# A change to a kernel

A Trainium2 kernel in Tile. Each change is traced through the code before it is run; then its result is given, and at the end why.

## The inputs

From the reference program:

~~~python
kernel_name = 'mk_sandwich_d2_jaxref_r4_e142e5'
~~~

The reference program's inputs, by name, type and shape:

~~~text
L0_attn_x: float32 [4, 1024, 256]
L0_attn_Wq: float32 [256, 256]
L0_attn_Wk: float32 [256, 256]
L0_attn_Wv: float32 [256, 256]
L0_attn_proj: float32 [256, 64]
L0_ffn_gate_w: float32 [8, 256]
L0_ffn_w_gate: float32 [8, 256, 352]
L0_ffn_w_up: float32 [8, 256, 352]
L0_ffn_w_down: float32 [8, 352, 256]
L0_ffn_sw_gate: float32 [256, 704]
L0_ffn_sw_up: float32 [256, 704]
L0_ffn_sw_down: float32 [704, 256]
L1_attn_Wq: float32 [256, 1024]
L1_attn_Wk: float32 [256, 1024]
L1_attn_Wv: float32 [256, 1024]
L1_attn_Wo: float32 [1024, 256]
L1_ffn_ln1_g: float32 [256]
L1_ffn_ln1_b: float32 [256]
L1_ffn_Wqkv: float32 [256, 768]
L1_ffn_Wproj: float32 [256, 256]
L1_ffn_ln2_g: float32 [256]
L1_ffn_ln2_b: float32 [256]
L1_ffn_Wgate: float32 [256, 8]
L1_ffn_W1: float32 [8, 256, 1024]
L1_ffn_b1: float32 [8, 1024]
L1_ffn_W2: float32 [8, 1024, 256]
L1_ffn_b2: float32 [8, 256]
~~~

## The kernel

This version passes the check below. Parts that the changes do not touch are left out, as marked.

~~~python
import math
from contextlib import ExitStack
import concourse.bass as bass
import concourse.tile as tile
from concourse import mybir
from concourse._compat import with_exitstack
from concourse.masks import make_causal_mask, make_identity, make_upper_triangular
F32 = mybir.dt.float32
BF16 = mybir.dt.bfloat16
I32 = mybir.dt.int32
AF = mybir.ActivationFunctionType
ALU = mybir.AluOpType
ENGINES = {mybir.EngineType.PE, mybir.EngineType.DVE, mybir.EngineType.Activation}
AX = mybir.AxisListType
PSUM = bass.MemoryType.PSUM
DRAM = bass.MemoryType.DRAM
P = 128
D = 256
NC = D // P
B = 4
L = 1024
TPB = L // P
NT = B * TPB
EPS = 1e-5
PF = 64
E = 8
# ... lines 27 to 32 left out
CAP = 1024
SLOTS = E * CAP
ROWS = SLOTS + P
MASK = -(2.0**100)
def chunks(width):
    return [(i, min(P, width - i * P)) for i in range((width + P - 1) // P)]
class Ctx:
    def __init__(self, ctx, tc):
        self.tc, self.nc = tc, tc.nc
        nc = tc.nc
        self.const = ctx.enter_context(tc.tile_pool(name="const", bufs=1))
        self.small = ctx.enter_context(tc.tile_pool(name="small", bufs=3))
# ... lines 45 to 47 left out
        self.mask = self.const.tile([P, P], F32, name="causal")
        make_causal_mask(nc, self.mask, MASK)
        self.ident16 = self.const.tile([P, P], BF16, name="ident16")
        nc.vector.tensor_copy(self.ident16, self.ident)
        self.mask16 = self.const.tile([P, P], BF16, name="causal16")
        nc.vector.tensor_copy(self.mask16, self.mask)
# ... lines 54 to 61 left out
    def big(self, name):
        return self.psum.tile([P, 1024], F32, tag="big", name=name)
    def bank(self, name):
        return self.psum.tile([P, 512], F32, tag="bank", name=name, bufs=self.banks)
    def tr(self, name):
        if self.banks:
            return self.bank(name)
        return self.psum.tile([P, 512], F32, tag="tr", name=name)
    def acc(self, name):
        if self.banks:
            return self.bank(name)
        return self.psum.tile([P, 512], F32, tag="acc", name=name)
    def copy(self, out, in_):
        self.turn ^= 1
        if self.turn:
            self.nc.vector.tensor_copy(out, in_)
        else:
            self.nc.scalar.copy(out, in_)
# ... lines 80 to 88 stand in the diff
        nc.vector.tensor_scalar(ve[:, :n], mv[:, :n, 1], EPS, None, ALU.add)
        nc.gpsimd.tensor_tensor(rstd[:, :n], ve[:, :n], self.mhalf[:, :n], ALU.pow)
        return mv, rstd
    def normalise(self, out, in_, st, j):
        mv, rstd = st
        self.nc.vector.tensor_scalar(
            out, in_, mv[:, j, 0:1], rstd[:, j : j + 1], ALU.subtract, ALU.mult
        )
    def add_normalised(self, x, rows, pool):
        st = self.stats(rows)
        for j, row in enumerate(rows):
            t = pool.tile([P, D], F32, tag="lnout", name="lnout", bufs=3)
            self.normalise(t, row, st, j)
            self.nc.gpsimd.tensor_tensor(x[j], x[j], t, ALU.add)
    def transposed(self, out, rows, affine=None):
        nc = self.nc
        for c in range(NC):
            for j in range(0, len(rows), 4):
# ... lines 107 to 117 left out
                else:
                    g, b = affine
                    nc.vector.tensor_scalar(
                        to, ps[:, : n * P], g[:, c : c + 1], b[:, c : c + 1],
                        ALU.mult, ALU.add,
                    )
    def logits(self, ps, xT, gate, first, n):
        for j in range(n):
            for c in range(NC):
                self.nc.tensor.matmul(
                    ps[:, (first + j) * E : (first + j + 1) * E],
                    xT[:, c, j * P : (j + 1) * P],
# ... lines 130 to 133 left out
    def router(self, ps):
        lg = self.small.tile([P, TPB, E], F32, tag="lg", name="lg")
        self.nc.vector.tensor_copy(lg.rearrange("p a e -> p (a e)"), ps[:, : TPB * E])
        return self.softmax(lg)
    def softmax(self, lg):
        nc, small = self.nc, self.small
        m = small.tile([P, TPB], F32, tag="lgm", name="lgm")
        nc.vector.tensor_reduce(m, lg, AX.X, ALU.max)
        nc.vector.tensor_tensor(lg, lg, self.wide(m), ALU.subtract)
        sc = small.tile([P, TPB, E], F32, tag="sc", name="sc")
        nc.scalar.activation(sc, lg, AF.Exp)
        s = small.tile([P, TPB], F32, tag="lgs", name="lgs")
        nc.vector.tensor_reduce(s, sc, AX.X, ALU.add)
        nc.vector.reciprocal(s, s)
        nc.vector.tensor_tensor(sc, sc, self.wide(s), ALU.mult)
# ... lines 149 to 152 left out
    def top(self, sc):
        nc, small = self.nc, self.small
        m = small.tile([P, TPB], F32, tag="topm", name="topm")
        nc.vector.tensor_reduce(m, sc, AX.X, ALU.max)
        eq = small.tile([P, TPB, E], F32, tag="topeq", name="topeq")
        nc.vector.tensor_tensor(eq, sc, self.wide(m), ALU.is_equal)
        nc.vector.tensor_tensor(eq, eq, self.rev, ALU.mult)
        r = small.tile([P, TPB], F32, tag="topr", name="topr")
        nc.vector.tensor_reduce(r, eq, AX.X, ALU.max)
        oh = small.tile([P, TPB, E], F32, tag="oh", name="oh", bufs=6)
        nc.vector.tensor_tensor(oh, self.rev, self.wide(r), ALU.is_equal)
        return oh
    def top2(self, sc):
        first = self.top(sc)
        rest = self.small.tile([P, TPB, E], F32, tag="rest", name="rest")
        self.nc.vector.scalar_tensor_tensor(rest, first, -2.0, sc, ALU.mult, ALU.add)
# ... lines 169 to 177 left out
class LinearAttention:
    def __init__(self, k, pool, Wq, Wk, WvT, proj):
        nc = k.nc
        self.k, self.pool = k, pool
        wq = per_chunk(nc, pool, Wq, "l0_wq", tag="xn", bufs=2)
        wk = per_chunk(nc, pool, Wk, "l0_wk", tag="xn", bufs=2)
# ... lines 184 to 186 left out
        for w, name in ((wq, "l0_mq"), (wk, "l0_mk")):
# ... lines 188 to 199 left out
            self.m.append(m)
    def features(self, out, ps, n):
# ... lines 202 to 205 left out
        nc.scalar.activation(t, t, AF.Exp)
        nc.vector.scalar_tensor_tensor(out, ps, 0.0, t, ALU.max, ALU.add)
    def batch(self, x, b):
# ... lines 209 to 211 left out
        st = k.stats(rows)
        xn = pool.tile([P, TPB, D], F32, tag="xn", name="xn", bufs=2)
        for j in range(TPB):
            k.normalise(xn[:, j, :], rows[j], st, j)
        xT = pool.tile([P, NC, L], F32, tag="xT", name="xT", bufs=2)
        k.transposed(xT, [xn[:, j, :] for j in range(TPB)])
        qT = pool.tile([PF, L], F32, tag="qf", name="qf", bufs=1)
        ps = k.big("ps_q")
        for h in range(0, L, 512):
            for c in range(NC):
                nc.tensor.matmul(
                    ps[:PF, h : h + 512], mq[:, c, :], xT[:, c, h : h + 512],
                    start=(c == 0), stop=(c == NC - 1),
                )
        self.features(qT, ps[:PF, :], L)
        kf = pool.tile([P, TPB * PF], F32, tag="kf", name="kf", bufs=2)
        ps = k.acc("ps_k")
        for j in range(TPB):
            for c in range(NC):
                nc.tensor.matmul(
                    ps[:, j * PF : (j + 1) * PF], xT[:, c, j * P : (j + 1) * P], mk[:, c, :],
# ... lines 233 to 236 left out
        ps = k.acc("ps_kx")
        for c in range(NC):
            for j in range(TPB):
                nc.tensor.matmul(
                    ps[:, c * PF : (c + 1) * PF],
                    xn[:, j, c * P : (c + 1) * P],
# ... lines 243 to 248 left out
        ps = k.acc("ps_kv")
# ... lines 250 to 255 left out
        y = xn
        for j in range(TPB):
# ... lines 258 to 261 left out
            z = k.small.tile([P, 1], F32, tag="z", name="z")
            nc.vector.tensor_scalar(z, ps[:, D : D + 1], 1e-8, None, ALU.add)
            nc.vector.reciprocal(z, z)
            nc.scalar.activation(y[:, j, :], ps[:, :D], AF.Copy, scale=z)
        k.add_normalised(rows, [y[:, j, :] for j in range(TPB)], pool)
class SwigluMoe:
    GROUP = 4
    WIDE = 2 * P
    BLOCKS = 2 * NT * P // WIDE + E - 1
    FC = len(chunks(F2))
    KEPT = 2
    AHEAD = 3
    def __init__(self, k, ctx, gateT, w_gate, w_up, w_down, sw_gate, sw_up, sw_down):
# ... lines 275 to 279 left out
        dram = ctx.enter_context(tc.tile_pool(name="moe_slots", bufs=1, space=DRAM))
# ... lines 281 to 285 left out
        for h in range(0, FS, F2):
# ... lines 287 to 294 left out
            self.shared.append((g, u, d))
# ... lines 296 to 299 left out
        def numbers(name, shape, pattern, base=0, mult=0):
            i = pool.tile([P, *shape], I32, name=f"{name}_i")
            nc.gpsimd.iota(i, pattern=pattern, base=base, channel_multiplier=mult)
# ... lines 303 to 308 left out
        self.part = numbers("part", [1], [[0, 1]], mult=1)
        self.column = numbers("column", [P], [[1, P]])
        self.token = numbers("token", [NT], [[P, NT]], base=-n, mult=1)
        self.before = pool.tile([P, E, E], F32, name="moe_before")
# ... lines 313 to 320 left out
        self.xT = {}
# ... lines 322 to 330 left out
    def route(self, x, b):
        k, nc, pool = self.k, self.k.nc, self.pool
        at = slice(b * TPB, (b + 1) * TPB)
        rows = [x[:, b * TPB + j, :] for j in range(TPB)]
        st = k.stats(rows)
        xn = pool.tile([P, TPB, D], F32, tag="moe_xn", name="moe_xn", bufs=2)
        self.xT[b] = pool.tile([P, NC, L], F32, tag="moe_xT", name="moe_xT", bufs=self.KEPT)
        for j in range(TPB):
            k.normalise(
                xn[:, j, :].rearrange("p (c d) -> p c d", c=NC),
                rows[j].rearrange("p (d c) -> p c d", c=NC), st, j,
            )
        nc.scalar.dma_start(
            self.rows_in[b * L : (b + 1) * L, :].rearrange("(n p) d -> p n d", p=P), xn
        )
        k.transposed(self.xT[b], [xn[:, j, :] for j in range(TPB)])
        ps = k.tr("ps_logits")
        k.logits(ps, self.xT[b], self.gate, 0, TPB)
        sc = k.router(ps)
        first, second = k.top2(sc)
        mask = k.small.tile([P, TPB, E], F32, tag="mask", name="mask", bufs=2)
        nc.vector.tensor_tensor(mask, first, second, ALU.add)
        comb = k.small.tile([P, TPB, E], F32, tag="comb", name="comb", bufs=2)
        nc.vector.tensor_tensor(comb, mask, sc, ALU.mult)
        s = k.small.tile([P, TPB], F32, tag="combs", name="combs")
        nc.vector.tensor_reduce(s, comb, AX.X, ALU.add)
        nc.vector.tensor_scalar(s, s, 1e-20, None, ALU.add)
        nc.vector.reciprocal(s, s)
        nc.vector.tensor_tensor(comb, comb, k.wide(s), ALU.mult)
        nc.vector.tensor_scalar(comb, comb, ROUTE_SCALE, None, ALU.mult)
        m2 = mask.rearrange("p a e -> p (a e)")
        ps = k.tr("ps_count")
# ... lines 363 to 365 left out
        before = k.small.tile([P, TPB, E], F32, tag="before", name="before", bufs=2)
# ... lines 367 to 375 left out
        count = k.small.tile([P, TPB, E], F32, tag="count", name="count", bufs=2)
# ... lines 377 to 380 left out
        t = k.small.tile([P, TPB, E], F32, tag="pick", name="pick", bufs=2)
        for i, oh in enumerate((first, second)):
            nc.gpsimd.tensor_copy(self.hot[:, at, i, :], oh)
            for out, values in ((self.rank, count), (self.weight, comb)):
                nc.vector.tensor_tensor(t, values, oh, ALU.mult)
                nc.vector.tensor_reduce(out[:, at, i], t, AX.X, ALU.add)
    def place(self):
# ... lines 388 to 395 left out
        def summed(a):
            out = new(a.shape[1])
            nc.vector.tensor_reduce(out, a, AX.X, ALU.add)
# ... lines 399 to 405 left out
        end = summed(tt(new(E, E), self.before, rows(size, E), ALU.mult))
        past = tt(new(nb, E - 1), self.block, rows(end[:, : E - 1], nb), ALU.is_ge)
        expert = summed(past)
        for i, out in enumerate(self.rows):
            each, at = (F2, (i - 1) * P) if i else (P, 0)
            row = new(nb)
            nc.vector.tensor_scalar(row, expert, float(each), float(at), ALU.mult, ALU.add)
            nc.vector.tensor_scalar(out, row, self.part, None, ALU.add)
# ... lines 414 to 416 left out
        nc.vector.tensor_scalar(first, first, float(self.WIDE), None, ALU.mult)
        hot = self.hot.rearrange("p n i e -> p (n i) e")
        slot = summed(tt(new(2 * NT, E), hot, rows(first, 2 * NT), ALU.mult))
# ... lines 420 to 423 left out
        nc.vector.tensor_scalar(hi, slot, 1.0 / P, 0.5 / P - 0.5, ALU.mult, ALU.add)
        nc.vector.tensor_scalar(hi, hi, 1.5 * 2.0**23, None, ALU.add)
        nc.vector.tensor_scalar(hi, hi, -1.5 * 2.0**23, None, ALU.add)
        nc.vector.scalar_tensor_tensor(lo, hi, -float(P), slot, ALU.mult, ALU.add)
        m = self.src.shape[1]
        ps = k.acc("ps_src")
        for j in range(2 * NT):
# ... lines 431 to 433 left out
            nc.vector.tensor_scalar(
                b[:, :m], self.column[:, :m], hi[:, j : j + 1],
                self.token[:, j // 2 : j // 2 + 1], ALU.is_equal, ALU.mult,
# ... lines 437 to 439 left out
    def swiglu(self, xT, cols, wg, wu):
# ... lines 441 to 443 left out
        for f, n in chunks(F2):
            ps = k.big("ps_gu")
            for half, w in ((0, wg), (1, wu)):
                for c in range(NC):
                    nc.tensor.matmul(
                        ps[:n, half * 512 : half * 512 + W],
                        w[:, c, f * P : f * P + n],
                        xT[:, c, cols],
# ... lines 452 to 455 left out
            nc.vector.tensor_tensor(hT[:n, f, :W], sg[:n], ps[:n, 512 : 512 + W], ALU.mult)
# ... lines 457 to 459 left out
        ps = k.acc("ps_y")
# ... lines 461 to 468 left out
    def always(self, b):
        k, nc = self.k, self.k.nc
        for g0 in range(0, TPB, self.GROUP):
            for h, (wg, wu, wd) in enumerate(self.shared):
                hT = self.swiglu(self.xT[b], slice(g0 * P, (g0 + self.GROUP) * P), wg, wu)
# ... lines 474 to 481 left out
    def fetch(self, j):
# ... lines 483 to 489 left out
        for i, w in enumerate(self.w_in):
            t = pool.tile([P, NC, F2], F32, tag=f"moe_w{i}", name="moe_w", bufs=self.AHEAD)
            rows(t.rearrange("p c n -> p (c n)"), w, 0, P)
            got.append(t)
# ... lines 494 to 497 left out
    def chosen(self, j):
        k, nc, pool = self.k, self.k.nc, self.work
        at = slice(j * self.WIDE, (j + 1) * self.WIDE)
        wg, wu, wd = self.got.pop(j)
# ... lines 502 to 509 left out
        xT = self.pool.tile([P, NC, L], F32, tag="moe_xT", name="moe_xTb", bufs=self.KEPT)
        ps = k.tr("ps_xin")
# ... lines 512 to 517 left out
        k.copy(xT[:, :, : self.WIDE], ps.rearrange("p (c t) -> p c t", c=NC))
        hT = self.swiglu(xT, slice(0, self.WIDE), wg, wu)
        ps = self.down(hT, 0, wd)
        y = pool.tile([P, 2, D], F32, tag="moe_yb", name="moe_yb", bufs=2)
        k.copy(y.rearrange("p t d -> p (t d)"), ps)
        nc.scalar.dma_start(self.slots_out[at, :].rearrange("(s p) d -> p s d", p=P), y)
    def combine(self, x, b):
        k, nc, pool = self.k, self.k.nc, self.work
        for n0 in range(b * TPB, (b + 1) * TPB, self.GROUP):
            tiles = range(n0, n0 + self.GROUP)
            got = self.pool.tile([P, TPB, D], F32, tag="moe_xn", name="moe_got", bufs=2)
            for n in tiles:
                for i in range(2):
# ... lines 531 to 536 left out
                    nc.vector.scalar_tensor_tensor(
                        y, t, self.weight[:, n, i : i + 1], y, ALU.mult, ALU.add
                    )
            k.add_normalised([x[:, n, :] for n in tiles], [self.y[:, n, :] for n in tiles], pool)
    def run(self, x):
        with self.k.tc.tile_pool(name="moe_work", bufs=1) as pool:
            self.work, self.got = pool, {}
            self.place()
            for b in range(B - 2, B):
                self.always(b)
            for j in range(self.BLOCKS):
                self.chosen(j)
                if j + self.AHEAD < self.BLOCKS:
                    self.fetch(j + self.AHEAD)
            for b in range(B):
                self.combine(x, b)
class CausalAttention:
    NP = H3 // 2
    G = 4
    def __init__(self, k, pool, Wq, Wk, Wv, Wo):
        nc = k.nc
        self.k, self.pool = k, pool
        self.wq = per_chunk(nc, pool, Wq, "l1_wq")
        self.wk = per_chunk(nc, pool, Wk, "l1_wk")
# ... lines 561 to 574 stand in the diff
            for n, step in enumerate(steps):
                b, hp, i = step
# ... lines 577 to 601 stand in the diff
                ps[:, c * P : (c + 1) * P], self.xn[b][:, j, c * P : (c + 1) * P], k.ident
            )
        k.copy(
            self.xT[b][:, :, j * P : (j + 1) * P],
            ps[:, : NC * P].rearrange("p (c t) -> p c t", c=NC),
        )
    def project(self, b, hp, which):
        k, nc, pool, xT = self.k, self.k.nc, self.pool, self.xT[b]
        if which == 2:
            t = pool.tile([P, TPB, 2, HD3], F32, tag="v", name="v", bufs=2)
            for h in range(0, TPB, 4):
                ps = k.bank("ps_v")
                for j in range(4):
                    for c in range(NC):
                        nc.tensor.matmul(
                            ps[:, j * P : (j + 1) * P], xT[:, c, (h + j) * P : (h + j + 1) * P],
                            self.wv[:, c, hp * P : (hp + 1) * P],
                            start=(c == 0), stop=(c == NC - 1),
                        )
                k.copy(t[:, h : h + 4].rearrange("p j a d -> p (j a d)"), ps)
            self.v[b, hp] = t
            return
        w, name = ((self.wq, "qT"), (self.wk, "kT"))[which]
        t = pool.tile([P, L], F32, tag=name, name=name, bufs=2)
        for h in range(0, L, 512):
            ps = k.bank("ps_qk")
            for c in range(NC):
                nc.tensor.matmul(
                    ps, w[:, c, hp * P : (hp + 1) * P], xT[:, c, h : h + 512],
                    start=(c == 0), stop=(c == NC - 1),
                )
            if which == 0:
                nc.scalar.activation(t[:, h : h + 512], ps, AF.Copy, scale=1.0 / math.sqrt(HD3))
            else:
                nc.vector.tensor_copy(t[:, h : h + 512], ps)
        self.qk[b, hp] = (*self.qk.get((b, hp), ()), t)
    def scores(self, step):
        k, nc, pool = self.k, self.k.nc, self.pool
        b, hp, i = step
        qT, kT = self.qk[b, hp]
        n = (i + 1) * P
        parts, nms = [], []
        for c in range(0, n, 512):
            w = min(512, n - c)
            last = c + w == n
            ps = [k.bank("ps_s") for _ in range(2)]
            for a in range(2):
# ... lines 649 to 667 stand in the diff
            nm = k.small.tile([P, 2], F32, tag="nm3", name="nm", bufs=6)
            nc.vector.tensor_tensor(nm, nms[0], nms[1], ALU.min)
        if i % self.G == 0:
            self.sums[b, hp, i // self.G] = k.small.tile(
                [P, self.G, 2, i // self.G + 1], F32, tag=f"sums{i // self.G}", name="sums", bufs=2
# ... lines 673 to 682 stand in the diff
        self.eT[step] = []
        if i % self.G == self.G - 1:
            sums = self.sums.pop((b, hp, i // self.G))
            r = k.small.tile([P, self.G, 2], F32, tag="r3", name="r3", bufs=2)
            if i // self.G:
                nc.vector.tensor_tensor(r, sums[:, :, :, 0], sums[:, :, :, 1], ALU.add)
                nc.vector.reciprocal(r, r)
            else:
                nc.vector.reciprocal(r, sums[:, :, :, 0])
            wide = pool.tile([P, self.G, 2, HD3], F32, tag="rw", name="rw", bufs=1)
            nc.gpsimd.tensor_copy(wide, r.unsqueeze(3).to_broadcast([P, self.G, 2, HD3]))
            self.r[step] = wide
    def turn(self, step, half):
        k, nc, pool = self.k, self.k.nc, self.pool
        blocks = self.e[step]
        banks = [blocks[c : c + 4] for c in range(0, len(blocks), 4)]
        at = len(banks) // 2
        for some in banks[at:] if half else banks[:at]:
            pt = k.bank("ps_eT")
# ... lines 702 to 706 left out
        if half == 1 and step in self.r:
            wide = self.r.pop(step)
            pt = k.bank("ps_r")
            for j in range(self.G):
                nc.tensor.transpose(
                    pt[:, j * P : (j + 1) * P], wide[:, j].rearrange("p a d -> p (a d)"), k.ident
                )
            self.rT = pool.tile([P, self.G * P], F32, tag="rT", name="rT", bufs=2)
            nc.scalar.copy(self.rT, pt)
    def values(self, step):
        k, nc, pool = self.k, self.k.nc, self.pool
        b, hp, i = step
        del self.e[step]
        eT, v = self.eT.pop(step), self.v[b, hp]
        if i % self.G == 0:
            self.o = k.psum.tile([P, 512], F32, tag="o", name="ps_o", bufs=1)
        at = i % self.G * P
        for t in range(i + 1):
            for a in range(2):
                nc.tensor.matmul(
                    self.o[a * HD3 : (a + 1) * HD3, at : at + P], v[:, t, a, :],
                    eT[a * (i + 1) + t],
                    start=(t == 0), stop=(t == i),
                )
        if i % self.G == self.G - 1:
            if hp == 0 and i < self.G:
                self.oT[b] = pool.tile([P, self.NP, L], F32, tag="oT", name="oT", bufs=1)
            i0 = i + 1 - self.G
# ... lines 735 to 754 stand in the diff
    NG = H4 // PER
    VW = HD4 + 1
    LEAD = 12
    BUSY = {mybir.EngineType.PE, mybir.EngineType.DVE, mybir.EngineType.Activation,
            mybir.EngineType.Pool}
    def __init__(self, k, ctx, keep, w):
        nc, tc = k.nc, k.tc
        self.k = k
        self.keep = keep
        self.affine1 = self.pair_of(w["ln1_g"], w["ln1_b"], "ln1")
        self.affine2 = self.pair_of(w["ln2_g"], w["ln2_b"], "ln2")
        self.wgate = per_chunk(nc, keep, w["Wgate"], "wgate")
        self.dest = keep.tile([P, NT, 2], I32, name="dest")
        self.gates = keep.tile([P, NT, 2], F32, name="gates")
        dram = ctx.enter_context(tc.tile_pool(name="slots", bufs=1, space=DRAM))
        self.slots_in = dram.tile([ROWS, D], F32, name="slots_in")
        self.slots_out = dram.tile([ROWS, D], F32, name="slots_out")
        pool = self.pool = ctx.enter_context(tc.tile_pool(name="rope", bufs=1))
# ... lines 773 to 798 left out
        self.wide_mask = pool.tile([P, 512], F32, name="wide_mask")
        nc.vector.memset(self.wide_mask, 0.0)
        nc.vector.tensor_copy(self.wide_mask[:, 512 - P :], k.mask)
# ... lines 802 to 814 left out
        for j in range(2):
            v = pool.tile([P, TPB, H4 * self.VW + self.SLOT - self.VW], F32, name=f"v4_{j}")
            nc.gpsimd.memset(v, 1.0)
            self.values.append(v)
        self.kT, self.qT, self.norm, self.nms, self.os = {}, {}, {}, {}, {}
# ... lines 820 to 827 left out
    def pair_of(self, g, b, name):
        out = []
        for src, s in ((g, "g"), (b, "b")):
# ... lines 831 to 833 left out
            out.append(t)
        return out
    def bank(self, tag):
        if tag == "misc":
            self.turns += 1
            tag = self.spare[self.turns % len(self.spare)]
        bufs = {"max": 3, "exp": 3, "sums": 1, "misc": 1}[tag]
        return self.psum.tile([P, 512], F32, tag=tag, name=f"ps_{tag}", bufs=bufs)
    def new(self, shape, name, bufs):
        return self.pool.tile([P, *shape], F32, tag=name, name=name, bufs=bufs)
    def run(self, x):
        self.x = x
        blocks = [(b, h) for b in range(B) for h in range(TPB // 4)]
# ... lines 847 to 858 left out
        with self.k.tc.manual_schedule(engines=self.BUSY):
# ... lines 860 to 863 left out
            for n, (a, q, half) in enumerate(steps):
# ... lines 865 to 873 left out
                if q is not None:
# ... lines 875 to 881 left out
                    if half != 1 and len(behind) > 1:
                        self.values_b(*behind.pop(0))
                    for r, ps in parts_b:
                        self.exp_b(s, et, r, ps)
                    if half != 0:
                        behind.append((s, et))
# ... lines 888 to 895 left out
    class Task:
        def __init__(self, name, due, fn, bank, after, soonest):
            self.name, self.due, self.fn, self.bank = name, due, fn, bank
            self.after, self.soonest = after, soonest
    def queue(self, blocks, groups, sets_a, sets_b, at_a, at_b):
        self.tasks = {}
        first, last = {}, {}
        for n, s in enumerate(sets_a):
            first.setdefault(s[:3], at_a[n])
            last[s[:3]] = at_a[n]
# ... lines 906 to 909 left out
        def add(name, due, fn, *args, bank=True, after=(), soonest=-10**6):
            self.tasks[name] = self.Task(name, due, lambda: fn(*args), bank, after, soonest)
        def ago(name, order, n, back):
            return [(name, *order[n - back])] if n >= back else []
        tiles = [(b, 4 * h + j) for b, h in blocks for j in range(4)]
        pairs = [(b, i // 2) for b, i in tiles[::2]]
        free = [0, 0]
        for n, (b, i) in enumerate(tiles):
# ... lines 918 to 923 left out
            if j == 0:
# ... lines 925 to 928 left out
                add(("stats", b, h), d - 28, self.stats_of, b, h, bank=False,
                    after=ago("rows", tiles, n, 5))
            add(("rows", b, i), d - 16, self.rows_of, b, i, bank=False,
                after=[("stats", b, h), *ago("hT", pairs, n // 2, 2)])
            if j % 2:
                add(("hT", b, i // 2), d - 18, self.turn_rows, b, i // 2,
                    after=[("rows", b, i - 1), ("rows", b, i), *ago("qkv1", tiles, n, 4)])
            add(("qkv0", b, i), d - 10, self.qkv, b, i, 0,
                after=[("hT", b, i // 2), *ago("rotate", tiles, n, 2)])
            add(("qkv1", b, i), d - 9, self.qkv, b, i, 1, after=[("qkv0", b, i)])
            add(("rotate", b, i), d - 7, self.rotate, b, i, bank=False,
                after=[("qkv1", b, i), *ago("pads", tiles, n, 1)])
            add(("pads", b, i), d - 5, self.pads, b, i, bank=False,
                after=[("rotate", b, i), *ago("ready", tiles, n, 1)])
# ... lines 943 to 946 left out
        for n, bhg in enumerate(groups):
            s = last[bhg]
            add(("nms", *bhg), s + 1, self.gather, *bhg, bank=False,
# ... lines 950 to 952 left out
            add(("of", *bhg), s + 4, self.sums_of, *bhg, soonest=s + 2,
                after=ago("oT", pairs, n // 4 * 2 + 1, 2))
        for n, (b, u) in enumerate(pairs):
            h, j = divmod(u, 2)
            s = end[b, h] + 5 + 2 * j
            add(("oT", b, u), s + 1, self.turn_out, b, u,
                after=[("of", b, h, g) for g in range(self.NG)] + ago("proj", pairs, n, 2),
                soonest=s)
            add(("proj", b, u), s + 4, self.project, b, u, after=[("oT", b, u)], soonest=s + 2)
            for i in (2 * u, 2 * u + 1):
                add(("stats2", b, i), s + 6 + i % 2, self.stats2_of, b, i, bank=False,
                    after=[("proj", b, u)], soonest=s + 4)
            if j == 1:
                add(("rstd2", b, h), s + 8, self.rstd2_of, b, h, bank=False,
                    after=[("stats2", b, 4 * h + v) for v in range(4)], soonest=s + 5)
            s = end[b, h] + 15 + 4 * j
            for i in (2 * u, 2 * u + 1):
                sent = [("route", b - 1, "send", i)] if b else []
                add(("t2", b, i), s + 2 + i % 2, self.t2_of, b, i, bank=False,
# ... lines 972 to 977 left out
        for b in range(B):
# ... lines 979 to 981 left out
            for n, (name, part, bank) in enumerate(self.routing(b)):
                name = ("route", b, *name)
                add(name, e + 2 * n + 2, part, bank=bank, after=before, soonest=e + 2 * n)
# ... lines 985 to 998 left out
    def between(self, n):
        for bank in (True, False):
            can = [
                t for t in self.tasks.values()
                if t.bank == bank and t.soonest <= n and not any(a in self.tasks for a in t.after)
# ... lines 1004 to 1011 left out
    def open_a(self, s, r, tag):
        b, h, g, i, c, w = s
        ps = self.bank(tag)
        rows = slice(r * self.SLOT, (r + 1) * self.SLOT)
# ... lines 1016 to 1020 left out
    def max_a(self, s, r, ps):
# ... lines 1022 to 1026 left out
        if c + w == (i + 1) * P:
            nc.vector.tensor_tensor_reduce(
                out=own, in0=own, in1=self.wide_mask[:, 512 - w :], scale=-1.0,
                scalar=-MASK, op0=ALU.add, op1=ALU.min, accum_out=out,
            )
        else:
            nc.vector.tensor_reduce(out, own, AX.X, ALU.max, negate=True)
    def gather(self, b, h, g):
        nc = self.k.nc
        nm = self.nms.pop((b, h, g))
        own = self.mpad.rearrange("p (i r) d -> p i r d", i=4)[:, :, :, HD4]
        if h == 0:
            nc.vector.tensor_copy(own, nm[:, 0])
        else:
            nc.vector.tensor_tensor(own, nm[:, 0], nm[:, 1], ALU.min)
    def augment(self, b, h, g):
        nc = self.k.nc
        pt = self.bank("misc")
# ... lines 1045 to 1055 left out
    def open_b(self, s, r, tag):
        b, h, g, t = s
        off = max(0, t - 4 * h) * P
        rows = slice(r * self.SLOT, (r + 1) * self.SLOT)
        ps = self.bank(tag)[:, : 512 - off]
# ... lines 1061 to 1065 left out
    def exp_b(self, s, et, r, ps):
        self.k.nc.scalar.activation(et[:, r, 512 - ps.shape[1] :], ps, AF.Exp)
# ... lines 1068 to 1076 left out
    def values_b(self, s, et):
        b, h, g, t = s
        off = max(0, t - 4 * h) * P
        first, last = (self.keys_of(h)[n] for n in (0, -1))
        if t == first:
            self.sums = self.bank("sums")
        for r in range(self.PER):
            at = r * self.SLOT
            v0 = (g * self.PER + r) * self.VW
            self.k.nc.tensor.matmul(
                self.sums[at : at + self.SLOT, off:],
                self.values[b % 2][:, t, v0 : v0 + self.SLOT], et[:, r, off:],
                start=(t == first), stop=(t == last),
            )
        if t == last:
            o = self.os[b, h, g] = self.new([512], "os", 3)
            self.k.nc.scalar.copy(o, self.sums)
    def stats_of(self, b, h):
        nc = self.k.nc
        st = self.new([4, 6], "st4", 2)
        mv = self.new([4, 2], "mv4", 2)
        n = b * TPB + 4 * h
        for j in range(4):
            nc.vector.bn_stats(st[:, j, :], self.x[:, n + j, :])
            nc.vector.bn_aggr(mv[:, j, :], st[:, j, :])
        tt = nc.gpsimd.tensor_tensor
        t, r1, s1, r2, s2 = (self.new([4], f"ln4{c}", 2) for c in range(5))
        mean, var = mv[:, :, 0], mv[:, :, 1]
# ... lines 1105 to 1107 left out
        tt(t, var, r1, ALU.mult)
        tt(t, t, r1, ALU.mult)
        tt(t, t, self.eps, ALU.add)
        tt(r2, t, half, ALU.pow)
        tt(r2, r2, r1, ALU.mult)
        tt(t, mean, self.minus, ALU.mult)
        tt(s1, t, r1, ALU.mult)
        tt(s2, t, r2, ALU.mult)
        self.norm[b, h] = r1, s1, r2, s2
    def rows_of(self, b, i):
        act = self.k.nc.scalar.activation
        r1, s1, r2, s2 = self.norm[b, i // 4]
# ... lines 1120 to 1122 left out
        act(h, x, AF.Identity, scale=r2[:, j : j + 1], bias=s2[:, j : j + 1])
        act(x, x, AF.Identity, scale=r1[:, j : j + 1], bias=s1[:, j : j + 1])
    def affine_to(self, out, ps, affine):
        g, s = affine
        for c in range(NC):
            self.k.nc.scalar.activation(
                out[:, c, :], ps[:, c * 2 * P : (c + 1) * 2 * P], AF.Identity,
                scale=g[:, c : c + 1], bias=s[:, c : c + 1],
            )
    def turn_to(self, rows):
        ps = self.bank("misc")
        for c in range(NC):
            for j, row in enumerate(rows):
                to = (2 * c + j) * P
                self.k.nc.tensor.transpose(
                    ps[:, to : to + P], row[:, c * P : (c + 1) * P], self.k.ident
                )
        return ps
    def turn_rows(self, b, u):
        ps = self.turn_to([self.hs.pop((b, i)) for i in (2 * u, 2 * u + 1)])
        hT = self.hTs[b, u] = self.new([NC, 2 * P], "hT4", 2)
        self.affine_to(hT, ps, self.affine1)
    def qkv(self, b, i, a):
# ... lines 1146 to 1151 left out
        ps = self.bank("misc")
# ... lines 1153 to 1158 left out
    def rotate(self, b, i):
        nc = self.k.nc
        qkv = self.rows.pop((b, i))
# ... lines 1162 to 1166 left out
        for s in range(2):
            nc.gpsimd.tensor_tensor(
                tb[:, :, :, s, :], qk[:, :, :, 1 - s, :],
                sin[:, :, s, :].unsqueeze(1).to_broadcast([P, H4, 2, h2]),
                ALU.mult,
            )
        nc.vector.tensor_tensor(
            ta, qkv[:, :, : 2 * HD4],
            self.cos[:, i].rearrange("p a d -> p (a d)").unsqueeze(1).to_broadcast([P, H4, 2 * HD4]),
            ALU.mult,
# ... lines 1177 to 1180 left out
    def pads(self, b, i):
        ta, tb = self.turned.pop((b, i))
# ... lines 1183 to 1187 left out
    def to_slots(self, b, i, a):
# ... lines 1189 to 1193 left out
        pt = self.bank("misc")
# ... lines 1195 to 1203 left out
    def sums_of(self, b, h, g):
        nc = self.k.nc
        ps = self.bank("misc")
        o = self.os.pop((b, h, g))
# ... lines 1208 to 1216 left out
        nc.vector.tensor_tensor(
            self.outs[b, h][:, :, g], o4[:, :, :, :HD4],
            r.unsqueeze(3).to_broadcast([P, 4, self.PER, HD4]), ALU.mult,
        )
    def turn_out(self, b, u):
        o = self.outs[b, u // 2]
        ps = self.turn_to(
            [o[:, i].rearrange("p g r d -> p (g r d)") for i in (u % 2 * 2, u % 2 * 2 + 1)]
        )
        oT = self.oTs[b, u] = self.new([NC, 2, P], "oT4", 2)
        self.k.nc.scalar.copy(oT.rearrange("p c j t -> p (c j t)"), ps)
    def project(self, b, u):
        oT = self.oTs.pop((b, u))
        pp = self.bank("misc")
        for j in range(2):
            for c in range(NC):
                self.k.nc.tensor.matmul(
                    pp[:, j * D : (j + 1) * D], oT[:, c, j, :], self.wproj[:, c, :],
# ... lines 1235 to 1239 left out
    def stats2_of(self, b, i):
# ... lines 1241 to 1243 left out
        st = self.new([6], "st2", 2)
        nc.vector.bn_stats(st, self.x[:, b * TPB + i, :])
        nc.vector.bn_aggr(self.mv2[b, i // 4][:, i % 4, :], st)
    def rstd2_of(self, b, h):
        tt = self.k.nc.gpsimd.tensor_tensor
        mv = self.mv2.pop((b, h))
# ... lines 1250 to 1254 left out
        self.norm[b, h] = r, s
    def t2_of(self, b, i):
# ... lines 1257 to 1259 left out
        self.k.nc.scalar.activation(
            t, self.x[:, b * TPB + i, :], AF.Identity, scale=r[:, j : j + 1],
            bias=s[:, j : j + 1],
        )
    def turn_t2(self, b, u):
        ps = self.turn_to([self.t2[b, i] for i in (2 * u, 2 * u + 1)])
        t = self.t2T[b, u] = self.new([NC, 2 * P], "t2T", 1)
        self.affine_to(t, ps, self.affine2)
    def logits_of(self, b, u):
# ... lines 1269 to 1271 left out
        xT = self.t2T.pop((b, u))
        ps = self.bank("misc")
# ... lines 1274 to 1282 left out
    def routing(self, b):
        k, nc, pool, small = self.k, self.k.nc, self.pool, self.k.small
# ... lines 1285 to 1294 left out
        def mask():
            own["mask"] = small.tile([P, TPB, E], F32, tag="mask", name="mask", bufs=2)
            nc.vector.tensor_tensor(own["mask"], *own["oh"], ALU.add)
# ... lines 1298 to 1307 left out
            before = own["before"] = small.tile(
                [P, TPB, E], F32, tag="before", name="before", bufs=2
            )
# ... lines 1311 to 1322 left out
            slot = own["slot"] = small.tile([P, TPB, E], F32, tag="slot", name="slot", bufs=2)
            nc.vector.tensor_tensor(slot, count, self.first, ALU.add)
        def choice(i):
# ... lines 1326 to 1332 left out
            at = slice(b * TPB, (b + 1) * TPB)
# ... lines 1334 to 1352 left out
        parts = [("scores", scores), ("top", first), ("second", second), ("mask", mask),
                 ("counts", counts), ("befores", befores), ("slots", slots)]
        parts = [((name,), part, name == "counts") for name, part in parts]
        parts += [(("choice", i), lambda i=i: choice(i), False) for i in range(2)]
        return parts + [(("send", j), lambda j=j: send([j]), False) for j in range(TPB)]
def gelu_experts(k, block, w, out, x, kept):
# ... lines 1359 to 1362 left out
    with ExitStack() as ctx:
# ... lines 1364 to 1372 left out
        for e in range(E):
# ... lines 1374 to 1382 left out
            xT = pool.tile([P, NC, CAP], F32, tag="xT", name="xT4", bufs=2)
# ... lines 1384 to 1407 left out
        G = 4
        for n0 in range(0, NT, G):
# ... lines 1410 to 1412 left out
            for n in range(n0, n0 + G):
                row = x[:, n, :]
# ... lines 1415 to 1429 left out
def sandwich(ctx, tc, w, out):
# ... lines 1431 to 1437 left out
    dram = ctx.enter_context(tc.tile_pool(name="kept", bufs=1, space=DRAM))
    kept = dram.tile([P, NT, D], F32, name="kept")
    with ExitStack() as stage:
# ... lines 1441 to 1445 left out
        with tc.tile_pool(name="first", bufs=1) as pool:
# ... lines 1447 to 1457 left out
        pool = stage.enter_context(tc.tile_pool(name="attn", bufs=1))
        attn = CausalAttention(k, pool, w["Wq1"], w["Wk1"], w["Wv1"], w["Wo1"])
        attn.run(x, kept)
    with tc.tile_pool(name="keep", bufs=1) as keep:
# ... lines 1462 to 1530 left out
~~~

## The check

Each version is built for the chip and then run in the instruction-level simulator with its race detector on. The run must end, and the outputs must be finite and agree with the reference within bounds. A version can fail by a data race, a semaphore race, a deadlock, NaN or inf, wrong values, a read of memory that it has not written, or a refusal by the build. The simulator fills memory that was never written with NaN and refuses most reads of bytes that still belong to an earlier tile. Tile gives a tile its slot at its first write; tiles of one tag take their slots in the order in which the code first writes them, while other ready work may be reordered; a deadlock over slots is found when the kernel is built.

## Change 1, to the kernel above

~~~diff
--- before.py
+++ after.py
@@ -80,9 +80,10 @@
     def stats(self, rows, kept=""):
         nc, n = self.nc, len(rows)
         st = self.small.tile([P, TPB, 6], F32, tag="st", name="st")
-        mv = self.small.tile([P, TPB, 2], F32, tag="mv" + kept, name="mv")
+        bufs = 8 if kept else 3
+        mv = self.small.tile([P, TPB, 2], F32, tag="mv" + kept, name="mv", bufs=bufs)
         ve = self.small.tile([P, TPB], F32, tag="ve", name="ve")
-        rstd = self.small.tile([P, TPB], F32, tag="rstd" + kept, name="rstd")
+        rstd = self.small.tile([P, TPB], F32, tag="rstd" + kept, name="rstd", bufs=bufs)
         for j, row in enumerate(rows):
             nc.vector.bn_stats(st[:, j, :], row)
             nc.vector.bn_aggr(mv[:, j, :], st[:, j, :])
@@ -561,14 +562,21 @@
         self.wv = per_chunk(nc, pool, Wv, "l1_wv")
         self.wo = pool.tile([P, self.NP, D], F32, name="l1_wo")
         nc.sync.dma_start(self.wo, Wo.rearrange("(c p) n -> p c n", p=P))
+        self.wide_mask = pool.tile([P, 512], F32, name="l1_mask")
+        nc.vector.memset(self.wide_mask, 0.0)
+        nc.vector.tensor_copy(self.wide_mask[:, 512 - P :], k.mask)
         self.xn, self.xT, self.qk, self.v, self.oT = {}, {}, {}, {}, {}
+        self.st, self.added = {}, {}
         self.e, self.eT, self.o, self.sums, self.r = {}, {}, {}, {}, {}
     def run(self, x, kept):
         pairs = [(b, hp) for b in range(B) for hp in range(self.NP)]
         steps = [(b, hp, i) for b, hp in pairs for i in range(TPB)]
         with self.k.tc.manual_schedule(engines=ENGINES):
             for j in range(TPB):
-                self.start(x, 0, j)
+                self.measure(x, 0, j)
+            for j in range(TPB):
+                self.norm(x, 0, j)
+                self.flip(0, j)
             for w in range(3):
                 self.project(0, 0, w)
             self.scores(steps[0])
@@ -577,25 +585,42 @@
                 if n + 1 < len(steps):
                     self.scores(steps[n + 1])
                 self.turn(step, 0)
-                if hp == self.NP - 2 and b + 1 < B:
-                    self.start(x, b + 1, i)
+                if b + 1 < B:
+                    at = n % (self.NP * TPB) - (self.NP - 3) * TPB
+                    if 0 <= at < TPB:
+                        self.measure(x, b + 1, at)
+                    if 0 <= at - 5 < TPB:
+                        self.norm(x, b + 1, at - 5)
+                    if 0 <= at - 7 < TPB:
+                        self.flip(b + 1, at - 7)
                 after = n // TPB + 1
                 if 2 <= i < 5 and after < len(pairs):
                     self.project(*pairs[after], i - 2)
-                if hp == 0 and b > 0 and 1 <= i < 5:
-                    self.finish(x, b - 1, range(2 * i - 2, 2 * i), kept)
+                if b > 0:
+                    at = hp * TPB + i - 1
+                    if 0 <= at < TPB:
+                        self.finish(b - 1, at)
+                    if 0 <= at - 2 < TPB:
+                        self.add(x, b - 1, at - 2, kept)
                 if n > 0:
                     self.values(steps[n - 1])
                 self.turn(step, 1)
             self.values(steps[-1])
-            self.finish(x, B - 1, range(TPB), kept)
-    def start(self, x, b, j):
-        k, nc, pool = self.k, self.k.nc, self.pool
+            for j in range(TPB + 2):
+                if j < TPB:
+                    self.finish(B - 1, j)
+                if j >= 2:
+                    self.add(x, B - 1, j - 2, kept)
+    def measure(self, x, b, j):
         if j == 0:
-            self.xn[b] = pool.tile([P, TPB, D], F32, tag="xn", name="xn3", bufs=2)
-            self.xT[b] = pool.tile([P, NC, L], F32, tag="xT", name="xT3", bufs=2)
+            self.xn[b] = self.pool.tile([P, TPB, D], F32, tag="xn", name="xn3", bufs=2)
+            self.xT[b] = self.pool.tile([P, NC, L], F32, tag="xT", name="xT3", bufs=2)
+        self.st[b, j] = self.k.stats([x[:, b * TPB + j, :]], "3")
+    def norm(self, x, b, j):
         row = x[:, b * TPB + j, :]
-        k.normalise(self.xn[b][:, j, :], row, k.stats([row]), 0)
+        self.k.normalise(self.xn[b][:, j, :], row, self.st.pop((b, j)), 0)
+    def flip(self, b, j):
+        k, nc = self.k, self.k.nc
         ps = k.bank("ps_t")
         for c in range(NC):
             nc.tensor.transpose(
@@ -649,19 +674,19 @@
                 rows = slice(a * HD3, (a + 1) * HD3)
                 nc.tensor.matmul(
                     ps[a][:, :w], qT[rows, i * P : (i + 1) * P], kT[rows, c : c + w],
-                    start=True, stop=not last,
+                    start=True, stop=True,
                 )
-            if last:
-                for a in range(2):
-                    nc.tensor.matmul(
-                        ps[a][:, w - P : w], k.ident16, k.mask16, start=False, stop=True
-                    )
             nm = k.small.tile([P, 2], F32, tag="nm3", name="nm", bufs=6)
             for a in range(2):
-                nc.vector.tensor_reduce(
-                    nm[:, a : a + 1], ps[a][:, :w], AX.X, ALU.max, negate=True
-                )
-            parts.append((c, w, ps))
+                s = ps[a][:, :w]
+                if last:
+                    nc.vector.tensor_tensor_reduce(
+                        out=s, in0=s, in1=self.wide_mask[:, 512 - w :], scale=-1.0,
+                        scalar=-MASK, op0=ALU.add, op1=ALU.min, accum_out=nm[:, a : a + 1],
+                    )
+                else:
+                    nc.vector.tensor_reduce(nm[:, a : a + 1], s, AX.X, ALU.max, negate=True)
+            parts.append((c, w, ps, -1.0 if last else 1.0))
             nms.append(nm)
         nm = nms[0]
         if len(nms) > 1:
@@ -673,10 +698,10 @@
             )
         sums = self.sums[b, hp, i // self.G]
         es = [pool.tile([P, L], F32, tag="e", name="e", bufs=4)[:, :n] for _ in range(2)]
-        for c, w, ps in parts:
+        for c, w, ps, sign in parts:
             for a in range(2):
                 nc.scalar.activation(
-                    es[a][:, c : c + w], ps[a][:, :w], AF.Exp, bias=nm[:, a : a + 1],
+                    es[a][:, c : c + w], ps[a][:, :w], AF.Exp, bias=nm[:, a : a + 1], scale=sign,
                     accum_out=sums[:, i % self.G, a, c // 512 : c // 512 + 1],
                 )
         self.e[step] = [e[:, t * P : (t + 1) * P] for e in es for t in range(i + 1)]
@@ -735,20 +760,24 @@
             nc.vector.tensor_tensor(
                 self.oT[b][:, hp, i0 * P : (i + 1) * P], self.o, self.rT, ALU.mult
             )
-    def finish(self, x, b, tiles, kept):
+    def finish(self, b, j):
         k, nc = self.k, self.k.nc
-        for j in tiles:
-            ps = k.bank("ps_wo")
-            for hp in range(self.NP):
-                nc.tensor.matmul(
-                    ps[:, :D], self.oT[b][:, hp, j * P : (j + 1) * P], self.wo[:, hp, :],
-                    start=(hp == 0), stop=(hp == self.NP - 1),
-                )
-            row = self.xn[b][:, j, :]
-            nc.vector.tensor_tensor(row, ps[:, :D], row, ALU.add)
-            k.add_normalised([x[:, b * TPB + j, :]], [row], self.pool)
-        at = slice(b * TPB + tiles[0], b * TPB + tiles[-1] + 1)
-        nc.sync.dma_start(kept[:, at, :], x[:, at, :])
+        ps = k.bank("ps_wo")
+        for hp in range(self.NP):
+            nc.tensor.matmul(
+                ps[:, :D], self.oT[b][:, hp, j * P : (j + 1) * P], self.wo[:, hp, :],
+                start=(hp == 0), stop=(hp == self.NP - 1),
+            )
+        row = self.xn[b][:, j, :]
+        nc.vector.tensor_tensor(row, ps[:, :D], row, ALU.add)
+        self.added[b, j] = k.stats([row], "3")
+    def add(self, x, b, j, kept):
+        k, nc, n = self.k, self.k.nc, b * TPB + j
+        t = self.pool.tile([P, D], F32, tag="lnout", name="lnout", bufs=3)
+        k.normalise(t, self.xn[b][:, j, :], self.added.pop((b, j)), 0)
+        nc.gpsimd.tensor_tensor(x[:, n, :], x[:, n, :], t, ALU.add)
+        if j % 2:
+            nc.sync.dma_start(kept[:, n - 1 : n + 1, :], x[:, n - 1 : n + 1, :])
 class RopeBlock:
     SLOT = 32
     PER = P // SLOT
~~~

### Trace

1. The diff, hunk by hunk.
 - `Ctx.stats`: tags `"mv" + kept` and `"rstd" + kept` get explicit `bufs=8 if kept else 3`.
 - `CausalAttention.__init__`: a new `self.wide_mask` [P, 512] F32 and two dicts, `self.st` and `self.added`.
 - `run`: `start` becomes `measure` / `norm` / `flip` at offsets 0, 5 and 7. `finish` becomes one tile per step, with `add` two steps later.
 - `measure`, `norm`, `flip`: they touch `xn` (2 slots), `xT` (2 slots), `mv3`, `rstd3` and the bank tag.
 - `scores`: the mask matmul goes, and a vector `tensor_tensor_reduce` writes the PSUM bank in place.
 - Exponential: `scale=sign`.
 - `finish` / `add`: these read `oT[b]` and `xn[b]`, write `x`, and store pairs of tiles to `kept`.

2. `stats`. With `kept=""` the count is 3, equal to `small`'s default `bufs=3`, so other callers are unchanged. With `"3"`, the opening loop makes eight `measure` calls before any `norm`: eight live `mv3` and eight live `rstd3`. Eight slots hold exactly that. In the loop, live results are about six from `measure` (lag 5) plus up to three from `finish` (lag 2). Could these overlap beyond eight? The `finish` results end at `at - 2 = 7`, that is hp = 1, i = 2. `measure` starts at hp = NP - 3. `NP = H3 // 2`, and H3 stands in a left-out line, but if NP is 4, at hp = 1, i = 2 only three `measure` results are live. This closes for NP of 4; other values of NP are not settled here.

3. New mask tile. `nc.vector.memset(self.wide_mask, 0.0)` fills 512 columns, then the last 128 are overwritten from `k.mask`, written in `Ctx.__init__`. The slice `[:, 512 - w :]` has width w, so shapes match for w = 128 through 512. It adds 2 KiB per partition; the total cannot be formed.

4. `scores`. Each bank now gets one matmul with `start=True, stop=True` over `[:, :w]`, so no accumulation is left open by the removed `ident16` matmul. The vector instruction reads `s` in PSUM and the mask in SBUF: one PSUM tensor input, which the Trainium skill's PSUM page permits (it warns only against two). The output is fp32, legal in PSUM. The same bank is read by the exponential later, after `nm`, a true dependency.

5. Sign of the mask. Does `scale=-1.0` apply before the add, giving -s + MASK? Then `min` would return a value near -2^100 and everything would break. `max_a` in `RopeBlock` uses the same operands, `scale=-1.0, scalar=-MASK, op0=ALU.add, op1=ALU.min`, with a wide mask copied from the same `k.mask`. It feeds the minimum into a negated-maximum path next to `tensor_reduce(..., negate=True)`. That is consistent only with -(s + mask): masked entries become about +2^100, the minimum is -max(s), and `scalar=-MASK` is a neutral start. Then `AF.Exp` with `scale=-1.0` and `bias=nm` gives exp(s - max), and masked entries give exp(-2^100) = 0. For unmasked parts `sign` is 1.0 and PSUM still holds s. `nm` for two parts is the minimum of two negated maxima, as before. Values hold.

6. `norm` and `flip` order. For batch b + 1, `flip(b+1, 7)` is at offset 14 from hp = NP - 3, that is hp = NP - 2, i = 6. `project(b+1, 0, 0)` comes at hp = NP - 1, i = 2, since `after` then names the next batch's first pair. So `xT[b+1]` is complete in code order before it is read.

7. `finish` against `oT`. Is `oT[b-1]` still alive at every read? The slot line, which no hunk alters, is in `values`: `if hp == 0 and i < self.G: self.oT[b] = pool.tile(..., tag="oT", name="oT", bufs=1)`, reached when `i % self.G == self.G - 1`, so i = 3 at hp = 0. The following `tensor_tensor` into `self.oT[b][:, hp, i0 * P : ...]` is its first write, on the vector engine. `values(steps[n - 1])` for (b, 0, 3) runs in the iteration with i = 4.

8. Old timing: `hp == 0 and b > 0 and 1 <= i < 5` finished tiles 0-1, 2-3, 4-5, 6-7 at i = 1, 2, 3, 4. The last pair, at i = 4, stands above `self.values(steps[n - 1])`. Every read of `oT[b-1]` thus preceded the first write of `oT[b]`; the single slot was just enough.

9. New timing: `at = hp * TPB + i - 1`, `if 0 <= at < TPB: self.finish(b - 1, at)`. Take b = 1.
 - hp = 0, i = 1: tile 0.
 - i = 2: tile 1.
 - i = 3: tile 2.
 - i = 4: tile 3, then `values((1, 0, 3))` first writes `oT[1]`.
 - i = 5: tile 4 reads `self.oT[0][:, hp, 512:640]`.
 - i = 6: tile 5; i = 7: tile 6.
 - hp = 1, i = 0: tile 7.
 Four tiles of `oT[0]` are read after the first write of `oT[1]` in code order, with one slot.

10. Can the slot be taken anyway? Tile's release of `oT[0]` depends on all its accessors, including the matmuls of `finish(0, 4)` to `finish(0, 7)`. So the vector write of `oT[1]` waits for these TensorE matmuls; it does not overwrite them, so this is neither a race nor stale data.

11. Can TensorE reach those matmuls while the vector engine waits? The loop sits in `manual_schedule(engines=ENGINES)` with PE, DVE and Activation, taken here to mean that these three keep code order. After the blocked write at i = 4, TensorE still has `turn(step, 1)` of i = 4, then at i = 5 the `scores` for i = 6, `turn(step, 0)`, and then `finish(0, 4)`. At i = 6, `turn(step, 0)` transposes the `e` of step 6, which needs the exponential with `bias=nm`, and `nm` is produced by vector instructions of `scores` issued at i = 5, after the blocked write. So `finish(0, 5)`, which stands after that `turn`, cannot be reached. `finish(0, 7)` is further away still.

12. The cycle is closed: the vector write of `oT[1]` waits for the release of `oT[0]`; the release waits for `finish(0, 5..7)` on TensorE; TensorE waits for exponentials that need vector results queued behind the write. The number of PSUM banks does not matter. It could only be escaped by moving vector work of step 6 ahead of the write, which the manual order on DVE excludes.

13. Remaining: `add`. `xn[b-1]` is last read at hp = 1, i = 2. With NP of 4, `norm(b+1, 0)`, the first write of the tile that takes its slot, is at hp = 1, i = 5. That closes. `kept` is stored at odd j after both rows have been added, tile pairs n - 1 and n, all eight per batch. The tail loop runs `finish` j = 0..7 and `add` j - 2 = 0..7, complete; with no later `oT` it has no slot conflict.

14. Weighing. The arithmetic and masks hold. The one fault is the spread of `finish` past i = 4 of the next batch while `oT` keeps `bufs=1`. It is met at b = 1 on any order that respects the manual schedule, and slot deadlocks are found at build time, before any value is computed. The forecast is a deadlock.

Verdict before the run: it deadlocks (chance of passing: 4 in 100).

### Result

The version deadlocked.

~~~text
DeadlockException: Deadlock detected!
Tile oT_9492 (needed by I-9493, InstTensorTensor from kernel.py::760) is waiting for a slot of tag 'oT' (without tag= or offset=, a tile's tag is its name) of pool 'attn' (bufs=1); all of that tag's slots are held by oT_6074.
Tile ps_o_9556 (needed by I-9557, InstMatmult from kernel.py::751) is waiting for a slot of tag 'o' of pool 'psum3' (bufs=1); all of that tag's slots are held by ps_o_9264.
If the tiles on a line above must be live at the same time, raise bufs= for their tag or give some of them another tag.
  line 1556, in kernel: with tile.TileContext(nc) as tc:
~~~

## Trying a fix

Steps 9 to 12 found it: `oT_9492`, first written by I-9493, waits for `oT_6074`. The message adds that TensorE stops at I-9557 in `values`, earlier than step 11 names: `ps_o_9556` needs `ps_o_9264`, which I-9493 reads. Slots by halves fit the new `finish` timing.

~~~diff
--- before.py
+++ after.py
@@ -755,16 +755,18 @@
                 )
         if i % self.G == self.G - 1:
-            if hp == 0 and i < self.G:
-                self.oT[b] = pool.tile([P, self.NP, L], F32, tag="oT", name="oT", bufs=1)
-            i0 = i + 1 - self.G
+            if hp == 0:
+                self.oT[b, i // self.G] = pool.tile(
+                    [P, self.NP, self.G * P], F32, tag="oT", name="oT", bufs=2
+                )
             nc.vector.tensor_tensor(
-                self.oT[b][:, hp, i0 * P : (i + 1) * P], self.o, self.rT, ALU.mult
+                self.oT[b, i // self.G][:, hp, :], self.o, self.rT, ALU.mult
             )
     def finish(self, b, j):
         k, nc = self.k, self.k.nc
         ps = k.bank("ps_wo")
+        oT, at = self.oT[b, j // self.G], j % self.G * P
         for hp in range(self.NP):
             nc.tensor.matmul(
-                ps[:, :D], self.oT[b][:, hp, j * P : (j + 1) * P], self.wo[:, hp, :],
+                ps[:, :D], oT[:, hp, at : at + P], self.wo[:, hp, :],
                 start=(hp == 0), stop=(hp == self.NP - 1),
             )
~~~

Tiles 0 to 3 are finished by i = 4, ahead of the next first half's write in `values`; tiles 4 to 7 are finished by hp = 1, i = 0, ahead of the second half's. Two half tiles take the space of the old one. What remains is a hidden deadlock over `xn`, `mv3`, `rstd3` or the banks: the first three close if NP is 4 or more, which is likely; the bank count is not printed. Chance of passing: 87 in 100.

The patched version passed the check.

The pass confirms that split halves end the slot deadlock; the patched version was not run on a chip. The patch cures the fault for the check and keeps the later `finish` and `add`, with no added order and the same `oT` bytes. Only `oT` had this slip among the printed tiles. The forecast's NP of 4 or more was a guess at a left-out line, and the pass does not give its value.

## Why change 1 failed

The rule is that a slot is freed only after all its tile's accessors, for `oT` here the last reader; it rests on the message and on steps 7 to 10. In the passing kernel, `1 <= i < 5` finished the last tiles at i = 4, above the `values` call that takes the slot. Change 1 put `finish(0, 4)` to `finish(0, 7)` after that call. The vector write I-9493 needs the slot that these reads still hold, and TensorE, before it can reach `finish(0, 5)`, stops at I-9557 for the `o` slot of `ps_o_9264`, which I-9493 has yet to read.

On a chip. The build stops while the instructions are being ordered, so no program exists and nothing reaches a chip.

The trace in hindsight. Steps 7 to 10 decided it: first write at i = 4, four tiles still to read. Step 11 omits `values((1, 0, 4))` at i = 5 from TensorE's order, so step 12 is false in "It could only be escaped by moving vector work of step 6 ahead of the write": the matmul into `ps_o` would still wait for that write. TensorE stops there, before it needs the exponentials of step 6, so step 12 also errs in "TensorE waits for exponentials". The recounts in steps 6, 8, 9 and 13 hold. Steps 2 and 13 assumed an NP of 4, and the order in step 11 assumed what `manual_schedule` does. The build's stop settled the `oT` doubt; the patched version keeps the stats slots and the mask, and passes with them.

To carry over. When reads of a tile are spread over more loop steps, check whether the last read still stands, in code order, before the first write of the tile that takes its slot. If it does not, check whether the reading engine can reach that read without passing anything that waits for the write, such as another slot that the write frees.
